# A change to a kernel

A Trainium2 kernel in raw Bass. Each change is traced through the code before it is run; then its result is given, and at the end why.

## The inputs

From the reference program:

~~~python
kernel_name = 'mk_perceiver_d1_seqx_r8_638a38'
~~~

The reference program's inputs, by name, type and shape:

~~~text
x: float32 [128, 32, 256]
ctx_1024: float32 [128, 257, 128]
L0_xattn_Wq: float32 [256, 2048]
L0_xattn_Wk: float32 [128, 2048]
L0_xattn_Wv: float32 [128, 2048]
L0_xattn_Wo: float32 [2048, 256]
L0_xattn_gq: float32 [128]
L0_xattn_gk: float32 [128]
L0_attn_mu_x: float32 [256]
L0_attn_Wx1: float32 [256, 160]
L0_attn_Wx2: float32 [5, 32, 256]
L0_attn_Wr: float32 [256, 128]
L0_attn_Ww1: float32 [256, 64]
L0_attn_Ww2: float32 [64, 128]
L0_attn_bw: float32 [128]
L0_attn_Wk: float32 [256, 128]
L0_attn_Wv: float32 [256, 256]
L0_attn_Wg: float32 [256, 256]
L0_attn_bonus: float32 [32, 4]
L0_attn_gn_w: float32 [8]
L0_attn_gn_b: float32 [8]
L0_attn_Wo: float32 [256, 256]
L0_ffn_w_gate: float32 [1024, 256]
L0_ffn_w_up: float32 [1024, 256]
L0_ffn_w_down: float32 [256, 1024]
~~~

## The kernel

This version passes the check below. Parts that the changes do not touch are left out, as marked.

~~~python
from contextlib import ExitStack
import concourse.bass as bass
from concourse import mybir
F32=mybir.dt.float32; F32R=mybir.dt.float32r; BF16=mybir.dt.bfloat16; I32=mybir.dt.int32
ACT=mybir.ActivationFunctionType; ALU=mybir.AluOpType; AX=mybir.AxisListType
P=128
MAGIC = 12582912.0
EPS = 1e-5
def new_semaphore(nc, held, name):
    held.append(nc.alloc_semaphore(name))
    return held[-1]
def ge(eng, sem, val):
    if isinstance(val, int) and val <= 0: return
    eng.wait_ge(sem, val)
def wait_apart(eng, mark, const, *waits):
    for sem, val in waits:
        ge(eng, sem, val)
    if const is None:
        eng.memset(mark, 0.0)
    else:
        eng.tensor_tensor(mark, const, const, ALU.mult)
def make_identity(eng, ident, sem):
    eng.memset(ident[:, :], 0.0).then_inc(sem, 1)
# ... lines 24 to 30 stand in the diff
    GROUPS = B // 4
    HALF = 4 * P
    CH = N // 2
    with ExitStack() as st:
        sb = lambda n, s, d: st.enter_context(nc.sbuf_tensor(n, s, d))
        pb = lambda n, s, d: st.enter_context(nc.psum_tensor(n, s, d))
        sem = lambda n: new_semaphore(nc, held, n)
        ident = sb("kn_ident", [P, P], F32)
        wk_hi = sb("kn_wk_hi", [P, N], F32R)
        wk_lo = sb("kn_wk_lo", [P, N], F32R)
        rows = [sb(f"kn_rows{i}", [P, 8, C], F32) for i in range(2)]
        ct_hi = [sb(f"kn_ct_hi{i}", [P, HALF], F32R) for i in range(2)]
        ct_lo = [sb(f"kn_ct_lo{i}", [P, HALF], F32R) for i in range(2)]
# ... lines 44 to 51 left out
        rk = [sb(f"kn_rk{i}", [P, 8 * H], F32) for i in range(2)]
# ... lines 53 to 63 left out
        rows_loaded = [sem(f"rows_loaded{i}") for i in range(2)]
# ... lines 65 to 67 left out
        ct_turned, hi_ready, lo_ready = sem("ct_turned"), sem("hi_ready"), sem("lo_ready")
        keys_ready, s_ready, g_ready = sem("keys_ready"), sem("s_ready"), sem("g_ready")
        half_ready, ssq_ready = sem("half_ready"), sem("ssq_ready")
# ... lines 71 to 76 stand in the diff
        SQUARES = [u for u in UNITS if u[0] == "S"]
        HALVED = [UNITS[n] for n in (0, 1, 2, 4, 5, 6)]
# ... lines 79 to 94 left out
        def _(sp):
            sp.dma_start(wk[:, :], wk_dram).then_inc(wk_loaded, 16)
            def load_rows(i, s):
                g = 2 * i + s
                ge(sp, ct_turned, 2 * g - 2)
                ge(sp, twice_ready, 2 * g - 2)
# ... lines 101 to 106 stand in the diff
                for half in range(2):
                    dst = rk_dram[bass.ds(4 * g, 4), :, half * P:(half + 1) * P].rearrange("b h s -> (b h) s")
                    sp.dma_start(dst, rkT[s][4 * half * H:4 * (half + 1) * H, :]).then_inc(rkt_stored[s], 16)
            load_rows(0, 0)
            load_rows(0, 1)
            sp.dma_start(wq[:, :, :], wq_dram.rearrange("(a p) n -> p a n", p=P)).then_inc(wq_loaded, 16)
            sp.dma_start(wv[:, :], wv_dram).then_inc(wvo_loaded, 16)
# ... lines 114 to 124 stand in the diff
            sp.dma_start(rk_dram[:, :, 2 * P:2 * P + 1], rk[0][0:B, 0:H].rearrange("p (h o) -> p h o", o=1),
                         allow_slow_non_contiguous=True).then_inc(stray_stored, 16)
            sp.wait_ge(stray_stored, 16)
            sp.wait_ge(wvo_loaded, 32)
# ... lines 129 to 134 stand in the diff
            def turn(m, j, loads):
                s, half = (j // 2) % 2, j % 2
                if half == 0:
                    pe.wait_ge(rows_loaded[s], loads)
                ge(pe, hi_ready, m)
                ge(pe, lo_ready, m)
                for k in range(4):
                    t = pe.transpose(turned[:, k * P:(k + 1) * P], rows[s][:, 4 * half + k, :], ident[:, :])
# ... lines 143 to 151 left out
            def project(i, j):
                m = 4 * i + j
                pe.wait_ge(hi_ready, m + 1)
                pe.wait_ge(lo_ready, m + 1)
                for n, (kind, k, c) in enumerate(UNITS):
                    hi, lo = (x[j % 2][:, k * P:(k + 1) * P] for x in (ct_hi, ct_lo))
# ... lines 158 to 163 left out
            def project_stray(m):
                pe.wait_ge(hi_ready, m + 1)
                pe.wait_ge(lo_ready, m + 1)
# ... lines 167 to 183 left out
            def turn_rk(g, s):
                pe.wait_ge(step_ready, 4 * g + 4)
                ge(pe, rkt_copied, g)
                pe.transpose(rk_turned[:, :], rk[s][:, :], ident[:, :]).then_inc(rkt_ready, 1)
# ... lines 188 to 214 left out
            turn_rk(2 * i + 1, 1)
        @block.scalar
# ... lines 217 to 224 stand in the diff
                s, half = (j // 2) % 2, j % 2
                if half == 0:
                    act.wait_ge(rows_loaded[s], loads)
                ge(act, twice_ready, m)
                act.activation(rows_hi[:, :], rows[s][:, 4 * half, :], ACT.Copy).then_inc(rows_hi_ready, 1)
# ... lines 230 to 239 left out
            def copy_rkt(g, s, stored):
                act.wait_ge(rkt_ready, g + 1)
                ge(act, rkt_stored[s], stored)
                act.activation(rkT[s][:, :], rk_turned[:, :], ACT.Copy).then_inc(rkt_copied, 1)
# ... lines 244 to 250 stand in the diff
                    if j == 0 and not first:
# ... lines 252 to 261 left out
                        squares(m, j, q)
# ... lines 263 to 269 stand in the diff
                act.activation(gram_hi[:, c * CH:(c + 1) * CH], keys[(c + 2) % 3][:, :], ACT.Copy).then_inc(gram_hi_ready, 1)
            act.wait_ge(eps_ready, 1)
            body(0, True)
            with act.Fori(1, GROUPS // 2 - 1) as i:
                body(i)
            body(GROUPS // 2 - 1)
            m = HALVES
# ... lines 277 to 280 left out
            roots(GROUPS - 1, 1, 16 * GROUPS)
            roots(GROUPS, 0, 16 * GROUPS + 2, H)
            copy_rkt(GROUPS - 2, 0, 32 * (GROUPS // 2 - 1))
            copy_rkt(GROUPS - 1, 1, 32 * (GROUPS // 2 - 1))
        @block.vector
        def _(dve):
# ... lines 287 to 294 stand in the diff
            def double_rows(m, j):
                s, half = (j // 2) % 2, j % 2
                dve.wait_ge(rows_hi_ready, m + 1)
                dve.scalar_tensor_tensor(out=twice[j % 2][:, :], in0=rows[s][:, 4 * half, :], scalar=2.0,
                                         in1=rows_hi[:, :].bitcast(F32), op0=ALU.mult, op1=ALU.subtract).then_inc(twice_ready, 1)
# ... lines 300 to 329 left out
            def body(i, first=False):
                for j in range(4):
                    m = 4 * i + j
                    weigh(m, j, 0)
                    if not first or j:
                        for n in range(4, 8):
# ... lines 336 to 342 stand in the diff
                    for n in range(4):
                        sums(m, j, n)
                    if j == 0 and not first:
# ... lines 346 to 352 stand in the diff
                dve.wait_ge(gram_hi_ready, c + 1)
                dve.tensor_tensor(gram_lo[:, w], keys[(c + 2) % 3][:, :], gram_hi[:, w].bitcast(F32), ALU.subtract).then_inc(gram_lo_ready, 1)
            body(0, True)
            with dve.Fori(1, GROUPS // 2 - 1) as i:
                body(i)
            body(GROUPS // 2 - 1)
            for n in range(4, 8):
                sums(HALVES - 1, 3, n)
            for c in range(2):
                dve.wait_ge(s_ready, 6 * HALVES + c + 1)
                dve.wait_ge(ms_ready, GROUPS - 1)
                dve.wait_ge(root_ready, GROUPS - 1)
# ... lines 365 to 368 left out
        def _(pool):
            make_identity(pool, ident, ident_ready)
            pool.wait_ge(ident_ready, 2)
            const = ident[0:1, 1:2]
# ... lines 373 to 385 left out
            def inverse_root(g, s, sums, width=8 * H):
                wait_apart(pool, mark[:, 2 * s:2 * s + 1], const, (ssq_ready, sums), (step_ready, 4 * g))
# ... lines 388 to 412 left out
PER = 8
def query_norms(nc, held, x_dram, wq, wq_hi, wq_lo, xT_dram, rq_dram):
    B, SQ, DIM = x_dram.shape
    N = wq_hi.shape[2]
    H = N // P
    PARTS = N // 512
    TILES = B * SQ // P
    x_tok = x_dram.rearrange("b q d -> (b q) d")
    with ExitStack() as st:
        def sb(n, s, d=F32): return st.enter_context(nc.sbuf_tensor("qn_" + n, s, d))
        def pb(n): return st.enter_context(nc.psum_tensor("qn_" + n, [P, 512], F32))
        def sem(n): return new_semaphore(nc, held, "qn_" + n)
        ident, mhalf = sb("ident", [P, P]), sb("mhalf", [P, H])
# ... lines 426 to 429 left out
        xT_hi, xT_lo = ([sb(f"xT_{w}{n}", [P, 2, P], F32R) for n in range(2)] for w in ("hi", "lo"))
# ... lines 431 to 433 left out
        rq = sb("rq", [P, TILES, H])
# ... lines 435 to 437 left out
        ident_ready, const_ready = sem("ident_ready"), sem("const_ready")
# ... lines 439 to 464 left out
        def _(pe):
# ... lines 466 to 471 left out
            def queries(t, c):
# ... lines 473 to 477 left out
                for a in range(2):
                    hi, lo = xT_hi[t % 2][:, a, :], xT_lo[t % 2][:, a, :]
# ... lines 480 to 528 left out
        def _(dve):
# ... lines 530 to 553 left out
            for c in range(PARTS):
# ... lines 555 to 558 left out
                dve.tensor_tensor(wq_lo[:, :, r], wq[:, :, r], wq_hi[:, :, r].bitcast(F32), ALU.subtract).then_inc(wlo_ready, 1)
# ... lines 560 to 567 left out
        def _(pool):
            make_identity(pool, ident, ident_ready)
            pool.wait_ge(const_ready, 1)
# ... lines 571 to 579 left out
            def inverse_root(t):
# ... lines 581 to 584 left out
                pool.tensor_tensor(rq[:, t, :], ms[:, :], mhalf[:, :], ALU.pow).then_inc(rq_ready, 1)
# ... lines 586 to 591 left out
            pool.wait_ge(rq_ready, 2 * TILES)
            for b in range(4):
# ... lines 594 to 600 stand in the diff
    H = N // P
    SBS = B // PER
    TOK = PER * SQ
    QUADS = B // 4
    W = SKV + 1
    SCALE = float(P) ** -0.5
    x_tok = x_dram.rearrange("b q d -> (b q) d")
    x1_tok = x1_dram.rearrange("b q d -> (b q) d")
    with ExitStack() as st:
        def sb(n, s, d, stack=st): return stack.enter_context(nc.sbuf_tensor("ca_" + n, s, d))
        def pb(n, s, d, stack=st): return stack.enter_context(nc.psum_tensor("ca_" + n, s, d))
        def sem(n): return new_semaphore(nc, held, "ca_" + n)
        with weights as sw:
            wqT = sb("wqT", [P, H, 2 * P], F32, sw)
            wkT, wvT = sb("wkT", [P, H, P], F32, sw), sb("wvT", [P, H, P], F32, sw)
            gq, gk, gain = sb("gq", [P, 1], F32, sw), sb("gk", [P, 1], F32, sw), sb("gain", [P, 1], F32, sw)
# ... lines 617 to 628 left out
            def _(sp):
                sp.dma_start(gq[:, :], gq_dram.rearrange("(p a) -> p a", a=1)).then_inc(gains_loaded, 16)
                sp.dma_start(gk[:, :], gk_dram.rearrange("(p a) -> p a", a=1)).then_inc(gains_loaded, 16)
# ... lines 632 to 671 left out
            def _(act):
                for n, (kind, k) in enumerate(STEPS):
# ... lines 674 to 685 left out
                    act.activation(out, b[:, :], ACT.Copy).then_inc(act_done, 1)
            @block.vector
            def _(dve):
# ... lines 689 to 692 left out
                for n, (kind, k) in enumerate(STEPS):
# ... lines 694 to 698 left out
                    if kind == "qk":
                        dve.wait_ge(act_done, by("act", n))
                        hi, lo = (w[:, k // 4, 4 * (k % 4):4 * (k % 4) + 4, :].rearrange("p h i -> p (h i)")
                                  for w in (qk_hi, qk_lo))
                        dve.tensor_tensor(lo, b[:, :], hi.bitcast(F32), ALU.subtract).then_inc(dve_done, 1)
                    if kind == "vo":
                        dve.wait_ge(act_done, by("act", n))
                        hi, lo = (w[:, 2 * k:2 * k + 2, :].rearrange("p h i -> p (h i)") for w in (vo_hi, vo_lo))
                        dve.tensor_tensor(lo, b[:, :], hi.bitcast(F32), ALU.subtract).then_inc(dve_done, 1)
        stray = sb("stray", [P, C], F32)
        stray_hi, stray_lo = sb("stray_hi", [P, B], F32R), sb("stray_lo", [P, B], F32R)
        xT = [sb(f"xT{n}", [P, 2, 2, TOK], F32R) for n in range(2)]
        rq_rows = [sb(f"rq_rows{n}", [P, 2, 4, 4], F32) for n in range(2)]
        u_hi, u_lo = sb("u_hi", [P, PER, 4, 4 * SQ], F32R), sb("u_lo", [P, PER, 4, 4 * SQ], F32R)
# ... lines 713 to 719 stand in the diff
        pl = [sb(f"pl{n}", [P, 4, 4], F32) for n in range(2)]
        ps_hi, ps_lo = ([sb(f"ps_{w}{n}", [16, P], F32R) for n in range(2)] for w in ("hi", "lo"))
        ps_diag = [sb(f"ps_diag{n}", [P, P], F32R) for n in range(2)]
        vs_rows = [sb(f"vs_rows{n}", [P, 2, DIM], F32R) for n in range(2)]
        oT_hi, oT_lo = ([sb(f"oT_{w}{n}", [P, H, P], F32R) for n in range(2)] for w in ("hi", "lo"))
        xres = [sb(f"xres{n}", [P, DIM], F32) for n in range(2)]
        x1 = [sb(f"x1_{n}", [P, DIM], F32) for n in range(2)]
# ... lines 727 to 729 left out
        b_ctx, b_val = pb("b_ctx", [P, 512], F32), pb("b_val", [P, 512], F32)
# ... lines 731 to 739 left out
        const_ready, diag_ready = sem("const_ready"), sem("diag_ready")
        vs_ready, vshi_ready, vslo_ready = sem("vs_ready"), sem("vshi_ready"), sem("vslo_ready")
        vs_stored = [sem(f"vs_stored{n}") for n in range(4)]
        rows_loaded = [sem(f"rows_loaded{n}") for n in range(4)]
# ... lines 744 to 750 stand in the diff
        p_turned, phi_ready, plo_ready, pshi_ready, pslo_ready = (sem(n) for n in ("p_turned", "phi_ready", "plo_ready", "pshi_ready", "pslo_ready"))
        val_ready, ohi_ready, olo_ready, out_ready, x1_ready = (sem(n) for n in ("val_ready", "ohi_ready", "olo_ready", "out_ready", "x1_ready"))
        mark = sb("mark", [1, 16], F32)
        def cell(column):
            return mark[:, column:column + 1]
        block = st.enter_context(nc.Block())
        ROUNDS = SBS // 2
        def live(b, n=B):
            return not isinstance(b, int) or 0 <= b < n
# ... lines 760 to 789 left out
        def u_pair(w, odd, n):
            half = slice(n % 2 * 2 * SQ, (n % 2 + 1) * 2 * SQ)
            cells = w[:, n // 2 * 2:n // 2 * 2 + 2, :, half].rearrange("p r c x -> p (r c) x") if odd else w[:, :, n // 2, half]
# ... lines 793 to 795 left out
        def u_batch(w, bb, g):
            n = bb % PER
            return w[:, 2 * g + n % 2, n // 2, :] if bb // PER % 2 else w[:, n, g, :]
# ... lines 799 to 808 stand in the diff
                    src = rk_dram[bass.ds(b, 1), hh:H:4, 0:SKV]
                    sp.dma_start(rk[n][hh * SQ:(hh + 1) * SQ, :, :], src.broadcast_to((SQ, 4, SKV))).then_inc(rk_loaded[n], 16)
            def load_x(i, n):
                ge(sp, u_ready, PER * (i - 1))
                sp.dma_start(xT[n][:, :, :, :].rearrange("p w a t -> p (w a t)").bitcast(F32),
                             xT_dram[bass.ds(i, 1), :, :, :, :, :].rearrange("i p w a t q -> p (i w a t q)")).then_inc(xT_loaded[n], 16)
            def load_rq(i, n):
                ge(sp, sc_used, 4 * PER * (i - 1))
                sp.dma_start(rq_rows[n][:, :, :, :].rearrange("p t g b -> p (t g b)"),
                             rq_dram[bass.ds(i, 1), :, :].rearrange("i p n -> p (i n)")).then_inc(rq_loaded[n], 16)
            def store_stray(Q, n):
                sp.wait_ge(pshi_ready, Q + 1)
                sp.wait_ge(pslo_ready, Q + 1)
                for w, tile in enumerate((ps_hi[n], ps_lo[n])):
                    sp.dma_start(ps_dram[bass.ds(Q, 1), w, :, :, :].rearrange("o c g x -> (o c g) x"), tile[:, :].bitcast(F32)).then_inc(ps_stored[n], 16)
            def load_stray(Q, n, done):
# ... lines 825 to 828 left out
                for w in range(2):
                    sp.dma_start(vs_rows[n][w * 64:(w + 1) * 64, 0, :].bitcast(F32),
                                 vs_dram[0, bass.ds(4 * Q, 4), :, :].rearrange("b h d -> (b h) d")).then_inc(ps_loaded[n], 16)
                sp.dma_start(vs_rows[n][0:64, 1, :].bitcast(F32), vs_dram[1, bass.ds(4 * Q, 4), :, :].rearrange("b h d -> (b h) d")).then_inc(ps_loaded[n], 16)
                sp.wait_ge(ps_stored[n], done)
                for w in range(2):
                    for c in range(4):
                        src = ps_dram[bass.ds(Q, 1), w, c, :, :].rearrange("o g (h q) -> (o g h) q", q=SQ)
# ... lines 837 to 842 stand in the diff
                for k in last_values(b):
                    n = next(n for n, (k0, k1) in enumerate(VS_SETS) if k0 <= k < k1)
                    for w, ready in enumerate((vshi_ready, vslo_ready)):
                        sp.wait_ge(ready, k + 1)
                        sp.dma_start(vs_dram[w, :, 2 * k:2 * k + 2, :].rearrange("b h d -> b (h d)"), vs_tiles[k][w].bitcast(F32)).then_inc(vs_stored[n], 16)
                if bb % PER == 3 and live(b):
                    i = 2 * r + bb // PER
# ... lines 850 to 853 left out
                if bb % 4 == 2 and live(quad(bb, r) - 1, QUADS):
# ... lines 855 to 858 left out
                    sp.dma_start(xres[n][:, :], x_tok[bass.ds(Q * P, P), :]).then_inc(xres_loaded[n], 16)
                if bb % 4 == 3 and live(quad(bb, r) - 1, QUADS):
                    load_stray(quad(bb, r) - 1, (bb // 4 + 1) % 2, 32 * (2 * r + (bb // 4 - 1) // 2 + 1))
                if bb % 4 == 0 and live(quad(bb, r) - 3, QUADS):
                    Q, n = quad(bb, r) - 3, (bb // 4 + 1) % 2
                    sp.wait_ge(x1_ready, Q + 1)
                    sp.dma_start(x1_tok[bass.ds(Q * P, P), :], x1[n][:, :]).then_inc(x1_stored[n], 16)
# ... lines 866 to 873 stand in the diff
            run(sp, slot)
# ... lines 875 to 877 left out
        def _(pe):
# ... lines 879 to 883 left out
            def queries(bank, n, x, odd):
                for k in range(2):
                    h = 2 * n + k
                    for a in range(2):
                        mm = triple(bank[:, k * TOK:(k + 1) * TOK], (qk_hi[:, a, h, :], qk_lo[:, a, h, :]),
                                    (x_columns(x, 0, a, odd), x_columns(x, 1, a, odd)), a == 0, a == 1)
                mm.then_inc(u_ready, 1)
            def queries_ahead(b, bb, r, n):
# ... lines 892 to 916 stand in the diff
                ge(pe, sc_used, 4 * b + g - 1)
                triple(b_sc[g % 2][:, 0:W], (u_batch(u_hi, bb, g), u_batch(u_lo, bb, g)), (cT_hi[n][:, :], cT_lo[n][:, :])).then_inc(sc_ready, 1)
            def turn_p(b, bb):
                pe.wait_ge(norm_ready, b + 1)
                if isinstance(b, int) and b == 0:
# ... lines 922 to 951 left out
            def slot(b, bb, r):
# ... lines 953 to 959 left out
                if live(b):
# ... lines 961 to 975 stand in the diff
                    outputs(Q, (bb - 6) // 4 % 2, (bb - 6) % 4, 2 * r + (bb - 6) // 8 + 1)
# ... lines 977 to 981 left out
            pe.transpose(b_out[:, 0:B], stray[0:B, :], ident[0:B, 0:B]).then_inc(stray_turned, 1)
            pe.wait_ge(xT_loaded[0], 16)
            for n in range(H // 2):
                if n == 3:
# ... lines 986 to 992 stand in the diff
        def _(act):
            def values_hi(k):
                act.wait_ge(vs_ready, k + 1)
                act.activation(vs_tiles[k][0], b_p[k % 2][:, :], ACT.Copy).then_inc(vshi_ready, 1)
# ... lines 997 to 1006 stand in the diff
                for k in last_values(b)[0:2]:
                    values_hi(k)
                if live(b - 2):
                    ge(act, val_ready, b - 2)
                    vs_free(act, b - 2, (None, 0, None, None))
# ... lines 1012 to 1019 stand in the diff
                    Q, n = quad(bb - 5, r), (bb - 5) // 4 % 2
                    if live(Q, QUADS):
                        act.wait_ge(pl_turned, Q + 1)
                        ge(act, ps_stored[n], 32 * (2 * r + (bb - 5) // 8))
                        act.activation(ps_hi[n][:, :], b_ctx[0:16, 2 * P:3 * P], ACT.Copy).then_inc(pshi_ready, 1)
# ... lines 1025 to 1030 left out
                if live(b - 2):
# ... lines 1032 to 1036 left out
                    act.activation(oT_hi[q][:, :, c * SQ:(c + 1) * SQ], b_val[:, :].rearrange("p (h q) -> p h q", q=SQ), ACT.Copy)\
                        .then_inc(ohi_ready, 1)
            act.wait_ge(stray_turned, 1)
# ... lines 1040 to 1046 stand in the diff
            def values_lo(k):
                dve.wait_ge(vshi_ready, k + 1)
                dve.tensor_tensor(vs_tiles[k][1], b_p[k % 2][:, :], vs_tiles[k][0].bitcast(F32), ALU.subtract).then_inc(vslo_ready, 1)
            def queries(bank, odd, n, done):
# ... lines 1051 to 1062 stand in the diff
                    vs_free(dve, b, (2, None, 3, None))
                waits = [(sc_ready, 4 * b + g + 1)]
                if g == 0:
                    waits += [(rk_loaded[n], 64 * ((b - n) // 2 + 1) if isinstance(b, int) else 32 * (b - n) + 64), (p_turned, 2 * b - 6)]
                if g == 0 and bb % PER == 0:
                    waits += [(rq_loaded[i], 16 * (r + 1))]
                wait_apart(dve, cell(g + 4 * (bb % 2)), None, *waits)
# ... lines 1070 to 1081 left out
            def slot(b, bb, r):
# ... lines 1083 to 1085 left out
                if (bb - 10) % 4 == 0:
                    Q, n = quad(bb - 10, r), (bb - 10) // 4 % 2
                    if live(Q, QUADS):
# ... lines 1089 to 1091 left out
                        dve.tensor_tensor(x1[n][:, :], b_out[:, 0:DIM], xres[n][:, :], ALU.add).then_inc(x1_ready, 1)
# ... lines 1093 to 1104 left out
                if live(b - 2):
                    ge(dve, val_ready, b - 2)
                    vs_free(dve, b - 2, (None, 0, None, None))
                    for k in range(2):
                        dve.wait_ge(phi_ready, 2 * (b - 2) + k + 1)
                        dve.tensor_tensor(pT_lo[:, k, :], b_p[k][:, :], pT_hi[:, k, :].bitcast(F32), ALU.subtract).then_inc(plo_ready, 1)
                if bb % PER:
                    queries_lo()
                Q = quad(bb - 5, r)
# ... lines 1114 to 1121 stand in the diff
                    n = (bb - 5) // 4 % 2
                    ge(dve, ps_stored[n], 32 * (2 * r + (bb - 5) // 8))
                    dve.tensor_tensor(ps_lo[n][:, :], b_ctx[0:16, 2 * P:3 * P], ps_hi[n][:, :].bitcast(F32), ALU.subtract).then_inc(pslo_ready, 1)
# ... lines 1125 to 1129 left out
                if live(b - 2):
                    out_lo(b - 2, bb - 2, r)
# ... lines 1132 to 1144 stand in the diff
            const = ident[0:1, 1:2]
            def split_rows(b, bb):
                n = bb % 4
                wait_apart(pool, cell(8 + n), const, (rows_loaded[n], 16 * ((b - n) // 4 + 1) if isinstance(b, int) else 4 * (b - n) + 16), (val_ready, b - 3))
                pool.tensor_scalar(row_hi[n][:, :, :], rows[n][:, :, :], 1.0, None, ALU.mult).then_inc(split_ready, 1)
# ... lines 1150 to 1157 stand in the diff
                if live(b - 1):
                    m, c, n = (bb - 1) % 2, (bb - 1) % 4, (bb - 1) // 4 % 2
# ... lines 1160 to 1167 left out
                if live(b + 1):
                    last_key(b + 1, bb + 1)
# ... lines 1170 to 1176 stand in the diff
                wg_dram, bonus_dram, gw_dram, gb_dram, wo_dram, x2_dram, ff_dram, ff_cols, ff_scale):
    B, SQ, DIM = x1_dram.shape
    NMIX, RLO = wx2_dram.shape[0:2]
    NH, HQK = bonus_dram.shape
    DK, DV, GLO = wr_dram.shape[1], wv_dram.shape[1], ww1_dram.shape[1]
# ... lines 1182 to 1184 left out
    T = 4
    GROUPS = SQ // T
    TOK = T * B
    ORDER = [1, 0, 2, 3, 4]
    with ExitStack() as st:
        def sb(n, s, d=F32): return st.enter_context(nc.sbuf_tensor("tm_" + n, s, d))
        def pb(n, w=512): return st.enter_context(nc.psum_tensor("tm_" + n, [P, w], F32))
        def sem(n): return new_semaphore(nc, held, "tm_" + n)
        ident = sb("ident", [P, P])
        wx1 = sb("wx1", [P, 2, NMIX * RLO])
        wx2, wx2l = sb("wx2", [P, DIM]), sb("wx2l", [RLO, DIM])
        wr, wk, wv, wg = sb("wr", [P, 2, DK]), sb("wk", [P, 2, DK]), sb("wv", [P, 2, DV]), sb("wg", [P, 2, DV])
        ww1, ww2 = sb("ww1", [P, 2, GLO]), sb("ww2", [GLO + 1, DK])
        wo = sb("wo", [P, 2, DIM])
# ... lines 1199 to 1207 left out
        xT = [sb(f"xT{n}", [P, 2, B + TOK]) for n in range(2)]
# ... lines 1209 to 1212 left out
        rk = [sb(f"rk{n}", [P, T, 2 * DK]) for n in range(2)]
# ... lines 1214 to 1234 left out
        ident_ready, const_ready = sem("ident_ready"), sem("const_ready")
# ... lines 1236 to 1249 left out
        def live(j):
            return 0 <= j < GROUPS
# ... lines 1252 to 1299 left out
        def _(pe):
# ... lines 1301 to 1381 left out
            def turn_weight(n):
# ... lines 1383 to 1385 left out
                for a in range(2):
                    ge(pe, cols_ready, 2 * (n - 1) + a + 1)
                    out = b_o[a][:, :].bitcast(BF16)
                    for r in range(8):
                        half, col = (r // 4, (r % 4) * DIM + a * P) if n < 2 else (r % 2, (4 * a + r // 2) * P)
# ... lines 1391 to 1812 left out
def feed_forward(nc, held, x2_dram, wgT, wuT, wdT, wscale, had_dram, out_dram):
    B, SQ, DIM = x2_dram.shape
# ... lines 1815 to 1817 left out
    TILES = SQ
    with ExitStack() as st:
        def sb(n, s, d=F32, stack=st): return stack.enter_context(nc.sbuf_tensor("ff_" + n, s, d))
        def pb(n, w=512, stack=st): return stack.enter_context(nc.psum_tensor("ff_" + n, [P, w], F32))
        def sem(n): return new_semaphore(nc, held, "ff_" + n)
        ident = sb("ident", [P, P])
# ... lines 1824 to 1844 left out
        had_loaded, id_ready, const_ready, had_ready = (sem(n) for n in ("had_loaded", "id_ready", "const_ready", "had_ready"))
# ... lines 1846 to 1855 left out
        def cell(column):
            return mark[:, column:column + 1]
        block = st.enter_context(nc.Block())
        QN, SM = 6, 5
        def live(t):
            return not isinstance(t, int) or 0 <= t < TILES
# ... lines 1862 to 2092 left out
        def _(pool):
            const = mhalf[0:1, 0:1]
# ... lines 2095 to 2106 left out
            def inverse_std(t, n):
                wait_apart(pool, cell(4 + n % 4), const, (mv_ready, t + 1), (quant, QN * (t - 4) + 4))
# ... lines 2109 to 2117 left out
            make_identity(pool, ident, id_ready)
            pool.wait_ge(const_ready, 1)
# ... lines 2120 to 2122 left out
def perceiver_layer(nc, x, ctx, wq, wk, wv, wo, gq, gk, mu, wx1, wx2, wr, ww1, ww2, bw, twk, twv, twg, bonus, gn_w, gn_b, two,
                    w_gate, w_up, w_down, hadamard, out):
# ... lines 2125 to 2130 stand in the diff
    rq = nc.dram_tensor("query_norms", [B // PER, P, PER * heads // 4], F32).ap()
    vs = nc.dram_tensor("last_values", [2, B, heads, DIM], F32).ap()
    ps = nc.dram_tensor("last_weights", [B // 4, 2, 4, heads // 4, 4 * SQ], F32).ap()
    held = []
    N = wk.shape[1]
    with ExitStack() as st:
        qk_hi, qk_lo = (st.enter_context(nc.sbuf_tensor(n, [P, 2, heads, P], F32R)) for n in ("qk_hi", "qk_lo"))
        vo_hi, vo_lo = (st.enter_context(nc.sbuf_tensor(n, [P, heads, DIM], F32R)) for n in ("vo_hi", "vo_lo"))
        ident = st.enter_context(nc.sbuf_tensor("ca_ident", [P, P], F32))
        weights = ExitStack()
# ... lines 2141 to 2151 stand in the diff
    held = []
    with ExitStack() as st:
# ... lines 2154 to 2156 left out
        time_mixing(nc, held, x1, mu, wx1, wx2, wr, ww1, ww2, bw, twk, twv, twg, bonus, gn_w, gn_b, two, x2, (w_gate, w_up, w_down), ff_cols, ff_scale)
        feed_forward(nc, held, x2, *ff_cols, ff_scale, hadamard, out)
# ... lines 2159 to 2162 left out
def kernel(**inputs):
# ... lines 2164 to 2171 left out
    rows = _np.arange(128)
# ... lines 2173 to 2175 left out
    for name, a in arrays.items():
        args.append(nc.dram_tensor(name, a.shape, _mybir.dt.from_np(a.dtype), kind="ExternalInput").ap())
    args.append(nc.dram_tensor("out_0_dram", arrays["in_x_dram"].shape, _mybir.dt.float32, kind="ExternalOutput").ap())
# ... lines 2179 to 2181 left out
~~~

## The check

Each version is built for the chip and then run in the instruction-level simulator with its race detector on. The run must end, and the outputs must be finite and agree with the reference within bounds. A version can fail by a data race, a semaphore race, a deadlock, NaN or inf, wrong values, a read of memory that it has not written, or a refusal by the build. The simulator fills memory that was never written with NaN and refuses most reads of bytes that still belong to an earlier tile.

## Change 1, to the kernel above

~~~diff
--- before.py
+++ after.py
@@ -24,7 +24,7 @@
     eng.wait_ge(sem, 1)
     eng.affine_select(out=ident[:, :], in_=ident[:, :], compare_op=ALU.not_equal, fill=1.0,
                       base=0, pattern=[[-1, P]], channel_multiplier=1).then_inc(sem, 1)
-def key_norms(nc, held, ctx_dram, wk_dram, rk_dram, wq_dram, wv_dram, wo_dram, wq, wk, wv, wo):
+def key_norms(nc, held, ctx_dram, wk_dram, rk_dram, ct_dram, wq_dram, wv_dram, wo_dram, wq, wk, wv, wo):
     B, SKV, C = ctx_dram.shape
     N = wk_dram.shape[1]
     H = N // P
@@ -71,6 +71,7 @@
         ms_ready, rkt_ready, rkt_copied = sem("ms_ready"), sem("rkt_ready"), sem("rkt_copied")
         rkt_stored = [sem(f"rkt_stored{i}") for i in range(2)]
         stray_stored = sem("stray_stored")
+        ct_stored = [sem(f"ct_stored{i}") for i in range(2)]
         wq_loaded, wvo_loaded = sem("wq_loaded"), sem("wvo_loaded")
         HALVES = 2 * GROUPS
         UNITS = [("G", 0, 0), ("S", 1, 0), ("S", 1, 1), ("S", 2, 0), ("G", 0, 1), ("S", 2, 1), ("S", 3, 0), ("S", 3, 1)]
@@ -101,6 +102,13 @@
                 for b in range(4):
                     src = ctx_dram[bass.ds(4 * g + b, 1), 0:2 * P, :].rearrange("b (h p) c -> p (b h) c", p=P)
                     sp.dma_start(rows[s][:, 2 * b:2 * b + 2, :], src).then_inc(rows_loaded[s], 16)
+            def store_columns(i, s):
+                for half in range(2):
+                    m = 4 * i + 2 * s + half
+                    for w, (tile, ready) in enumerate(((ct_hi[half], hi_ready), (ct_lo[half], lo_ready))):
+                        sp.wait_ge(ready, m + 1)
+                        sp.dma_start(ct_dram[bass.ds(2 * m, 2), w, :, :].rearrange("b c k -> c b k"),
+                                     tile[:, :].rearrange("p (b k) -> p b k", b=2).bitcast(F32)).then_inc(ct_stored[half], 16)
             def store_rk(i, s):
                 g = 2 * i + s
                 sp.wait_ge(rkt_copied, g + 1)
@@ -114,11 +122,14 @@
             sp.dma_start(wo[:, :, :], wo_dram.rearrange("(h p) n -> p h n", p=P)).then_inc(wvo_loaded, 16)
             with sp.Fori(0, GROUPS // 2 - 1) as i:
                 for s in range(2):
+                    store_columns(i, s)
                     load_rows(i + 1, s)
                     store_rk(i, s)
+            store_columns(GROUPS // 2 - 1, 0)
             sp.wait_ge(ct_turned, 2 * (GROUPS - 2) + 2)
             sp.wait_ge(twice_ready, 2 * (GROUPS - 2) + 2)
             sp.dma_start(rows[0][0:B, 0, :], ctx_dram[:, 2 * P, :]).then_inc(rows_loaded[0], 16)
+            store_columns(GROUPS // 2 - 1, 1)
             for s in range(2):
                 store_rk(GROUPS // 2 - 1, s)
             sp.wait_ge(step_ready, 4 * GROUPS + 4)
@@ -129,6 +140,7 @@
             sp.wait_ge(wq_loaded, 16)
             for s in range(2):
                 sp.wait_ge(rkt_stored[s], 16 * 2 * (GROUPS // 2))
+                sp.wait_ge(ct_stored[s], 32 * (HALVES // 2))
         @block.tensor
         def _(pe):
             pe.wait_ge(ident_ready, 2)
@@ -217,8 +229,9 @@
         def _(act):
             act.wait_ge(wk_loaded, 16)
             act.activation(wk_hi[:, :], wk[:, :], ACT.Copy).then_inc(w_hi_ready, 1)
-            def split_hi(m, j):
+            def split_hi(m, i, j):
                 act.wait_ge(ct_turned, m + 1)
+                ge(act, ct_stored[j % 2], 32 * (2 * i + j // 2))
                 ge(act, keys_ready, 8 * (m - 1))
                 act.activation(ct_hi[j % 2][:, :], turned[:, :], ACT.Copy).then_inc(hi_ready, 1)
             def split_rows(m, j, loads):
@@ -244,7 +257,7 @@
             def body(i, first=False):
                 for j in range(4):
                     m = 4 * i + j
-                    split_hi(m + 1, j + 1)
+                    split_hi(m + 1, i, j + 1)
                     if not isinstance(m, int) or m + 1 < HALVES:
                         split_rows(m + 1, (j + 1) % 4, 64 * (i + (j + 1) // 4) + 64)
                     squares(m, j, 0)
@@ -263,7 +276,7 @@
             for c in range(2):
                 act.wait_ge(wk_turned, c + 1)
                 act.activation(sqS[c][:, :], keys[c][:, :], ACT.Copy).then_inc(wkT_ready, 1)
-            split_hi(0, 0)
+            split_hi(0, 0, 0)
             split_rows(0, 0, 64)
             for c in range(2):
                 act.wait_ge(gram_filled, c + 1)
@@ -287,8 +300,9 @@
             dve.memset(eps[:, :], 1e-5).then_inc(eps_ready, 1)
             dve.wait_ge(w_hi_ready, 1)
             dve.tensor_tensor(wk_lo[:, :], wk[:, :], wk_hi[:, :].bitcast(F32), ALU.subtract).then_inc(w_lo_ready, 1)
-            def split_lo(m, j):
+            def split_lo(m, i, j):
                 dve.wait_ge(hi_ready, m + 1)
+                ge(dve, ct_stored[j % 2], 32 * (2 * i + j // 2))
                 ge(dve, keys_ready, 8 * (m - 1))
                 dve.tensor_tensor(ct_lo[j % 2][:, :], turned[:, :], ct_hi[j % 2][:, :].bitcast(F32),
                                   ALU.subtract).then_inc(lo_ready, 1)
@@ -336,7 +350,7 @@
                             sums(m - 1, (j - 1) % 4, n)
                     if not isinstance(i, int):
                         sums_g[0] = 2 * i + j // 2 - 1
-                    split_lo(m + 1, j + 1)
+                    split_lo(m + 1, i, j + 1)
                     if not isinstance(m, int) or m + 1 < HALVES:
                         double_rows(m + 1, (j + 1) % 4)
                     weigh(m, j, 1)
@@ -346,7 +360,7 @@
                         rough_inverse(2 * i - 1)
                     if j == 2:
                         rough_inverse(2 * i)
-            split_lo(0, 0)
+            split_lo(0, 0, 0)
             double_rows(0, 0)
             for c in range(2):
                 w = slice(c * CH, (c + 1) * CH)
@@ -594,7 +608,7 @@
                 for h in range(4):
                     src = rq[b * SQ:(b + 1) * SQ, :, :].rearrange("p t (g h) -> p t g h", h=4)[:, :, :, h]
                     pool.tensor_copy(rq_rows[h * SQ:(h + 1) * SQ, :, :, b], src).then_inc(rows_ready, 1)
-def cross_attention(nc, held, x_dram, ctx_dram, wq, wk, wv, wo, qk_hi, qk_lo, vo_hi, vo_lo, gq_dram, gk_dram, rk_dram, xT_dram, rq_dram, vs_dram, ps_dram, x1_dram, weights, ident):
+def cross_attention(nc, held, x_dram, ctx_dram, wq, wk, wv, wo, qk_hi, qk_lo, vo_hi, vo_lo, gq_dram, gk_dram, rk_dram, ct_dram, xT_dram, rq_dram, vs_dram, ps_dram, x1_dram, weights, ident):
     B, SQ, DIM = x_dram.shape
     SKV, C = ctx_dram.shape[1:]
     N = wk.shape[1]
@@ -713,7 +727,7 @@
         rows = [sb(f"rows{n}", [P, 2, C], F32) for n in range(4)]
         row_hi, row_lo = ([sb(f"row_{w}{n}", [P, 2, C], F32R) for n in range(4)] for w in ("hi", "lo"))
         rk = [sb(f"rk{n}", [P, 4, SKV], F32) for n in range(2)]
-        cT_hi, cT_lo = ([sb(f"cT_{w}{n}", [P, W], F32R) for n in range(2)] for w in ("hi", "lo"))
+        cT_hi, cT_lo = ([sb(f"cT_{w}{n}", [P, W], F32R) for n in range(4)] for w in ("hi", "lo"))
         sc = [sb(f"sc{n}", [P, 4, SKV], F32) for n in range(4)]
         top, low, den, rden = ([sb(f"{w}{n}", [P, 4], F32) for n in range(2)] for w in ("top", "low", "den", "rden"))
         pT_hi, pT_lo = sb("pT_hi", [P, 2, 512], F32R), sb("pT_lo", [P, 2, 512], F32R)
@@ -744,7 +758,7 @@
         rk_loaded, xT_loaded, rq_loaded, ps_stored, ps_loaded, xres_loaded, x1_stored = \
             ([sem(f"{w}{n}") for n in range(2)] for w in ("rk_loaded", "xT_loaded", "rq_loaded", "ps_stored", "ps_loaded", "xres_loaded", "x1_stored"))
         u_ready, uhi_ready, ulo_ready = sem("u_ready"), sem("uhi_ready"), sem("ulo_ready")
-        c_turned, chi_ready, clo_ready, cs_ready = sem("c_turned"), sem("chi_ready"), sem("clo_ready"), sem("cs_ready")
+        ct_loaded, cs_ready = [sem(f"ct_loaded{n}") for n in range(4)], sem("cs_ready")
         pl_ready, pl_turned = sem("pl_ready"), sem("pl_turned")
         sc_ready, sc_used, low_ready, exp_ready = sem("sc_ready"), sem("sc_used"), sem("low_ready"), sem("exp_ready")
         rden_ready, norm_ready, split_ready = sem("rden_ready"), sem("norm_ready"), sem("split_ready")
@@ -799,10 +813,13 @@
         @block.sync
         def _(sp):
             def load_rows(b, n):
-                ge(sp, c_turned, b - 3)
                 ge(sp, split_ready, 2 * b - 6)
                 sp.dma_start(rows[n][:, :, :], ctx_dram[bass.ds(b, 1), 0:2 * P, :].rearrange("b (a p) c -> p (b a) c", p=P))\
                     .then_inc(rows_loaded[n], 16)
+            def load_ct(b, n):
+                ge(sp, sc_ready, 4 * b - 12)
+                for w, tile in enumerate((cT_hi[n], cT_lo[n])):
+                    sp.dma_start(tile[:, 0:2 * P].bitcast(F32), ct_dram[bass.ds(b, 1), w, :, :].rearrange("b c k -> c (b k)")).then_inc(ct_loaded[n], 16)
             def load_rk(b, n):
                 ge(sp, sc_used, 4 * b - 4)
                 for hh in range(4):
@@ -837,6 +854,7 @@
                         sp.dma_start(ps_diag[n][w * 64 + c * H:w * 64 + (c + 1) * H, c * SQ:(c + 1) * SQ].bitcast(F32), src).then_inc(ps_loaded[n], 16)
             def slot(b, bb, r):
                 if live(b + 2):
+                    load_ct(b + 2, (bb + 2) % 4)
                     load_rows(b + 2, (bb + 2) % 4)
                 if live(b + 1):
                     load_rk(b + 1, (bb + 1) % 2)
@@ -866,8 +884,10 @@
             sp.dma_start(stray[0:B, :], ctx_dram[:, 2 * P, :]).then_inc(stray_loaded, 16)
             load_x(0, 0)
             load_rq(0, 0)
+            load_ct(0, 0)
+            load_rk(0, 0)
             load_rows(0, 0)
-            load_rk(0, 0)
+            load_ct(1, 1)
             load_rows(1, 1)
             load_x(1, 1)
             sp.wait_ge(diag_ready, 2)
@@ -892,25 +912,16 @@
                 odd = next_odd(bb)
                 if n == 0:
                     pe.wait_ge(xT_loaded[odd], 16 * (r + bb // PER + 1))
-                if n == PER - 1:
-                    pe.wait_ge(clo_ready, b + 2)
-                else:
+                if n != PER - 1:
                     pe.wait_ge(ulo_ready, pairs_before(b, bb))
                 queries(pair_bank(n), n, xT[odd], odd)
-            def turn_ctx(b, bb):
-                n = bb % 4
-                pe.wait_ge(rows_loaded[n], 16 * ((b - n) // 4 + 1) if isinstance(b, int) else 4 * (b - n) + 16)
-                for a in range(2):
-                    mm = pe.transpose(b_ctx[:, a * P:(a + 1) * P], rows[n][:, a, :], ident[:, :])
-                mm.then_inc(c_turned, 1)
             def turn_last(Q, n):
                 pe.wait_ge(pl_ready, 4 * Q + 4)
                 pe.transpose(b_ctx[0:16, 2 * P:3 * P], pl[n][:, :, :].rearrange("p c g -> p (c g)"), ident[:, :]).then_inc(pl_turned, 1)
             def scores(b, bb, g):
-                n = bb % 2
+                n = bb % 4
                 if g == 0:
-                    pe.wait_ge(chi_ready, b + 1)
-                    pe.wait_ge(clo_ready, b + 1)
+                    pe.wait_ge(ct_loaded[n], 32 * ((b - n) // 4 + 1) if isinstance(b, int) else 8 * (b - n) + 32)
                     pe.wait_ge(cs_ready, 2 * b + 2)
                 if bb % PER == 0:
                     pe.wait_ge(ulo_ready, b + 2 * g + 2)
@@ -961,15 +972,12 @@
                     scores(b, bb, 2)
                     scores(b, bb, 3)
                 Q = quad(bb - 6, r)
-                ge(pe, clo_ready, b + 1 if live(b) else B)
                 if bb % PER == 0 and live(b):
                     ge(pe, ulo_ready, pairs_before(b, bb))
                 if bb % 4 == 2 and live(Q, QUADS):
                     pe.wait_ge(pslo_ready, Q + 1)
                 if bb % 4 == 1 and live(quad(bb - 5, r), QUADS):
                     turn_last(quad(bb - 5, r), (bb - 5) // 4 % 2)
-                if live(b + 1):
-                    turn_ctx(b + 1, bb + 1)
                 for k in last_values(b)[2:4]:
                     values_last(k)
                 if live(Q, QUADS):
@@ -986,7 +994,6 @@
                     pe.wait_ge(stray_split, 2)
                 ge(pe, ulo_ready, n - 3)
                 queries(b_u0[n % 4], n, xT[0], 0)
-            turn_ctx(0, 0)
             pe.wait_ge(ulo_ready, H // 2)
             run(pe, slot)
         @block.scalar
@@ -997,10 +1004,6 @@
             def queries(bank, odd, n, done):
                 act.wait_ge(u_ready, done)
                 act.activation(u_pair(u_hi, odd, n), bank[:, :].rearrange("p (h b q) -> p h b q", h=2, b=PER), ACT.Copy).then_inc(uhi_ready, 1)
-            def ctx_hi(b, bb):
-                act.wait_ge(c_turned, b + 1)
-                ge(act, sc_ready, 4 * b - 4)
-                act.activation(cT_hi[bb % 2][:, 0:2 * P], b_ctx[:, 0:2 * P], ACT.Copy).then_inc(chi_ready, 1)
             def slot(b, bb, r):
                 for k, n in enumerate(pairs_ahead(b - 1, bb - 1)):
                     queries(pair_bank(n), next_odd(bb - 1), n, b - 1 + PER + k)
@@ -1012,8 +1015,6 @@
                     for k in range(2):
                         act.wait_ge(p_turned, 2 * (b - 2) + k + 1)
                         act.activation(pT_hi[:, k, :], b_p[k][:, :], ACT.Copy).then_inc(phi_ready, 1)
-                if live(b + 1):
-                    ctx_hi(b + 1, bb + 1)
                 for k in last_values(b)[2:4]:
                     values_hi(k)
                 if bb % 4 == 1:
@@ -1040,7 +1041,6 @@
             act.activation(stray_hi[:, :], b_out[:, 0:B], ACT.Copy).then_inc(stray_split, 1)
             for n in range(H // 2):
                 queries(b_u0[n % 4], 0, n, n + 1)
-            ctx_hi(0, 0)
             run(act, slot)
         @block.vector
         def _(dve):
@@ -1051,12 +1051,6 @@
                 dve.wait_ge(uhi_ready, done)
                 dve.tensor_tensor(u_pair(u_lo, odd, n), bank[:, :].rearrange("p (h b q) -> p h b q", h=2, b=PER), u_pair(u_hi, odd, n).bitcast(F32),
                                   ALU.subtract).then_inc(ulo_ready, 1)
-            def ctx_lo(b, bb):
-                n = bb % 2
-                dve.wait_ge(chi_ready, b + 1)
-                ge(dve, sc_ready, 4 * b - 4)
-                dve.tensor_tensor(cT_lo[n][:, 0:2 * P], b_ctx[:, 0:2 * P], cT_hi[n][:, 0:2 * P].bitcast(F32), ALU.subtract)\
-                    .then_inc(clo_ready, 1)
             def scaled(b, bb, r, g):
                 n, i = bb % 2, bb // PER % 2
                 if g == 0:
@@ -1114,8 +1108,6 @@
                 last = bb % 4 == 1 and live(Q, QUADS)
                 if last:
                     dve.wait_ge(pshi_ready, Q + 1)
-                if live(b + 1):
-                    ctx_lo(b + 1, bb + 1)
                 for k in last_values(b)[2:4]:
                     values_lo(k)
                 if last:
@@ -1132,13 +1124,12 @@
             for w in ps_diag:
                 dve.memset(w[:, :].bitcast(F32), 0.0).then_inc(diag_ready, 1)
             for w in (cT_hi, cT_lo):
-                for n in range(2):
+                for n in range(4):
                     dve.memset(w[n][:, W - 1:W].bitcast(F32), 0.0).then_inc(const_ready, 1)
             dve.wait_ge(stray_split, 1)
             dve.tensor_tensor(stray_lo[:, :], b_out[:, 0:B], stray_hi[:, :].bitcast(F32), ALU.subtract).then_inc(stray_split, 1)
             for n in range(H // 2):
                 queries(b_u0[n % 4], 0, n, n + 1)
-            ctx_lo(0, 0)
             run(dve, slot)
         @block.gpsimd
         def _(pool):
@@ -1150,8 +1141,8 @@
                 pool.wait_ge(split_ready, 2 * b + 1)
                 pool.tensor_tensor(row_lo[n][:, :, :], rows[n][:, :, :], row_hi[n][:, :, :].bitcast(F32), ALU.subtract).then_inc(split_ready, 1)
             def last_key(b, bb):
-                n = bb % 2
-                wait_apart(pool, cell(12 + n), const, (sc_ready, 4 * b - 4))
+                n = bb % 4
+                wait_apart(pool, cell(12 + n), const, (sc_ready, 4 * b - 12))
                 for w, s in ((cT_hi, stray_hi), (cT_lo, stray_lo)):
                     pool.tensor_copy(w[n][:, 2 * P:2 * P + 1], s[:, bass.ds(b, 1)].bitcast(F32)).then_inc(cs_ready, 1)
             def slot(b, bb, r):
@@ -1170,7 +1161,7 @@
                 if live(b):
                     split_rows(b, bb)
             pool.wait_ge(stray_split, 2)
-            pool.wait_ge(const_ready, 4)
+            pool.wait_ge(const_ready, 8)
             last_key(0, 0)
             run(pool, slot)
 def time_mixing(nc, held, x1_dram, mu_dram, wx1_dram, wx2_dram, wr_dram, ww1_dram, ww2_dram, bw_dram, wk_dram, wv_dram,
@@ -2125,6 +2116,7 @@
     B, SQ, DIM = x.shape
     heads = wk.shape[1] // P
     rk = nc.dram_tensor("key_norms", [B, heads, (ctx.shape[1] + 3) // 4 * 4], F32).ap()
+    ct = nc.dram_tensor("context_columns", [B, 2, P, 2 * P], F32).ap()
     x1 = nc.dram_tensor("x_after_attention", [B, SQ, DIM], F32).ap()
     x2 = nc.dram_tensor("x_after_mixing", [B, SQ, DIM], F32).ap()
     xT = nc.dram_tensor("normed_columns", [B // PER, P, 2, 2, PER * SQ // P, P], F32).ap()
@@ -2141,11 +2133,11 @@
         wq_raw = weights.enter_context(nc.sbuf_tensor("wq_raw", [P, 2, N], F32))
         wk_raw, wv_raw = (weights.enter_context(nc.sbuf_tensor(n, [P, N], F32)) for n in ("wk_raw", "wv_raw"))
         wo_raw = weights.enter_context(nc.sbuf_tensor("wo_raw", [P, heads, DIM], F32))
-        key_norms(nc, held, ctx, wk, rk, wq, wv, wo, wq_raw, wk_raw, wv_raw, wo_raw)
+        key_norms(nc, held, ctx, wk, rk, ct, wq, wv, wo, wq_raw, wk_raw, wv_raw, wo_raw)
         with ExitStack() as sq:
             wq_hi, wq_lo = (sq.enter_context(nc.sbuf_tensor(n, [P, 2, N], F32R)) for n in ("wq_hi", "wq_lo"))
             query_norms(nc, held, x, wq_raw, wq_hi, wq_lo, xT, rq)
-        cross_attention(nc, held, x, ctx, wq_raw, wk_raw, wv_raw, wo_raw, qk_hi, qk_lo, vo_hi, vo_lo, gq, gk, rk, xT, rq, vs, ps, x1, weights, ident)
+        cross_attention(nc, held, x, ctx, wq_raw, wk_raw, wv_raw, wo_raw, qk_hi, qk_lo, vo_hi, vo_lo, gq, gk, rk, ct, xT, rq, vs, ps, x1, weights, ident)
     nc.all_engine_barrier()
     nc.clear_and_free_semaphores(held)
     nc.all_engine_barrier()
~~~

### Trace

1. Hunks in order.
- `key_norms` gains `ct_dram`.
- New semaphores `ct_stored[0..1]`.
- SP gains `store_columns(i, s)`: it reads `ct_hi[half]` and `ct_lo[half]` and writes `ct_dram[2m:2m+2, w]`, adding 16 per DMA.
- The SP loop calls it before `load_rows` and `store_rk`. The tail calls it twice, and final waits follow.
- ACT `split_hi(m, i, j)` and DVE `split_lo(m, i, j)` wait on `ct_stored[j % 2]`; their callers pass `i`.
- `cross_attention` gains `ct_dram`; `cT_hi` and `cT_lo` go from 2 to 4 buffers each; `ct_loaded[0..3]` replaces `c_turned`, `chi_ready` and `clo_ready`.
- SP gains `load_ct`; `load_rows` loses its `c_turned` wait; the prologue is reordered.
- PE loses `turn_ctx` and the `clo_ready` waits, and `scores` uses `bb % 4`. ACT loses `ctx_hi`, DVE loses `ctx_lo`.
- Memsets run over 4 buffers; `last_key` uses `bb % 4`, cells 12 to 15 and 4b-12; `const_ready` goes to 8.
- The top level adds the DRAM tensor `context_columns` `[B, 2, P, 2P]`.

2. Is the stored layout the one read back? `turn` puts `rows[s][:, 4 * half + k, :]` in columns `k*128`. The row index is `(b h)`, so half 0 holds batches 0 and 1 of the group, with 256 columns each in `(h p)` order. With m = 4i+2s+half and g = 2i+s, the first batch is 4g+2*half = 2m, matching `bass.ds(2 * m, 2)`. `load_ct` reads `c (b k)` as 128 by 256, in key order. The shapes and the order agree.

3. Are the `ct_stored` counts right? Each `(m, half)` store adds 32. Buffer parity `j % 2` before m = 4i+j needs (m - j%2)/2 = 2i + j//2 earlier stores. For m=1 that is 0, for m=2 it is 1 (32), for m=4 called as i=0, j=4 it is 2 (64). On the stray, i = GROUPS/2-1 and j=4 give 32*GROUPS, the same total as the final wait `32 * (HALVES // 2)`. The number is exact, so every store of that parity must really have been issued by then.

4. Can DVE's wait be met by the hi store of its own m? `split_lo(m)` first waits `hi_ready >= m+1`, and ACT gave that only after waiting for the same 32*k. The threshold has therefore been passed before the new store can begin; there is no ambiguity here.

5. Does the SP queue issue those stores in time? Program order of the loop for i=0:
- `store_columns(0,0)`: m=0 and m=1, waits `hi_ready`/`lo_ready` 1, then 2.
- `load_rows(1,0)`: waits `ct_turned` 2 and `twice_ready` 2.
- `store_rk(0,0)`: `sp.wait_ge(rkt_copied, g + 1)`, i.e. 1.
- `store_columns(0,1)`: m=2 and m=3.
- `load_rows(1,1)`, `store_rk(0,1)`.
The store of m=2 thus sits behind `rkt_copied >= 1`.

6. Who gives `rkt_copied` its first increment, and when? Only `copy_rkt` on ACT does, through `.then_inc(rkt_copied, 1)`. Its calls inside `body` are in left-out lines, but the printed tail fixes their lag. After `body(GROUPS // 2 - 1)`, ACT runs `copy_rkt(GROUPS - 2, 0, ...)` and `copy_rkt(GROUPS - 1, 1, ...)`. With i = GROUPS/2-1 these are groups 2i and 2i+1, so that `body(i)` copied neither. The PE tail likewise ends with `turn_rk(2 * i + 1, 1)`. The printed guard `if j == 0 and not first:` on ACT fits work for earlier groups starting in the next body. Group 0 is therefore copied in `body(1)`, not in `body(0, True)`.

7. Did the old code tolerate that lag? `load_rows(1,1)` also sat behind `store_rk(0,0)`, but it feeds group 3, m=6, first split in `body(1)` at j=1. A copy at j=0 of `body(1)` comes before that. It worked because nothing ACT needed in `body(0)` lay behind `store_rk(0,0)`.

8. Now ACT in `body(0, True)`:
- j=0: `split_hi(1, 0, 1)` waits `ct_stored[1]` 0, no wait.
- j=1: `split_hi(2, 0, 2)` waits `ct_stored[0] >= 32`, met by m=0's two DMAs.
- j=2: `split_hi(3, 0, 3)` waits `ct_stored[1] >= 32`, met by m=1.
- j=3: `split_hi(4, 0, 4)` waits `ct_stored[0] >= 64`, which needs m=2's stores.
Those come from `store_columns(0,1)`, which SP reaches only after `rkt_copied >= 1`. ACT gives that only in `body(1)`, after this `split_hi(4)`. ACT waits for SP and SP waits for ACT. Nothing else increments `ct_stored[0]`, so it stays at 32.

9. Could timing avoid the cycle? Both edges are program order plus a semaphore, independent of DMA speed. DVE's `split_lo(4)` stops too, on `hi_ready >= 5`; PE's `project` of m=4 then has no columns. A middle trip has the same shape: `split_hi(4i+4)` needs m=4i+2, held behind the copy of group 2i. On the last trip SP is outside the loop, and both `store_columns` calls precede `store_rk(GROUPS // 2 - 1, s)`.

10. The cross-attention half, briefly. `load_ct(b)` waits `sc_ready` 4b-12 = 4(b-4)+4, all four scores of the previous owner of the slot. `ct_loaded[n]` at b=4, n=0 is 64, two loads of 32; the loop form 8(b-n)+32 also gives 64. `load_rows` keeps `split_ready` 2b-6 = 2(b-4)+2, Pool's last read of that slot, and PE no longer reads `rows`. `last_key` touches only column 256, `load_ct` 0 to 255, the memset 257. `const_ready` 8 = 2*4, and cell 15 is inside `mark` `[1, 16]`.

11. Removing `pe.wait_ge(clo_ready, b + 2)` at n = PER-1 leaves the bank of `pair_bank(7)` without that wait. `pair_bank` is left out, so its bank reuse cannot be settled here. The four added `[P, 258]` fp32 buffers cost about 4.1 KB per partition; the total cannot be formed. The bank question is not reached if step 8 holds.

12. Weighing: the cycle in step 8 arises in the first kernel phase on every schedule, ahead of the unresolved bank question. Its one inferred link is the copy lag, which the ACT and PE tails both support. The run is expected to stop with ACT at `ct_stored[0] >= 64` and SP at `rkt_copied >= 1`: a deadlock.

Verdict before the run: it deadlocks (chance of passing: 6 in 100).

### Result

The version deadlocked.

~~~text
DeadlockException: Deadlock detected!
simulate(): machine quiescent with 40 timeline(s) still parked — deadlock:
  core 0 I-1279: parked on SemWait { wait: SyncWait { sync_type: semaphore, id: 131, ant_name: Some("ct_stored0"), wait_mode: sem_ge_imm, wait_value: Some(64), wait_reg: None }, receive_overhead_ns: 4 }
  core 0 I-1778: parked on SemWait { wait: SyncWait { sync_type: semaphore, id: 118, ant_name: Some("hi_ready"), wait_mode: sem_ge_imm, wait_value: Some(5), wait_reg: None }, receive_overhead_ns: 11 }
  core 0 I-20907: parked on SemWait { wait: SyncWait { sync_type: semaphore, id: 127, ant_name: Some("rkt_copied"), wait_mode: sem_ge_reg, wait_value: None, wait_reg: Some("SP_tmp_143") }, receive_overhead_ns: 0 }
  core 0 I-2264: parked on SemWait { wait: SyncWait { sync_type: semaphore, id: 121, ant_name: Some("s_ready"), wait_mode: sem_ge_imm, wait_value: Some(19), wait_reg: None }, receive_overhead_ns: 8 }
  core 0 I-537: parked on SemWait { wait: SyncWait { sync_type: semaphore, id: 121, ant_name: Some("s_ready"), wait_mode: sem_ge_imm, wait_value: Some(19), wait_reg: None }, receive_overhead_ns: 29 }
[cut]
~~~

## Trying a fix

Step 8 found this fault: `ct_stored0` waits for 64, `hi_ready` for 5, and SP's register wait is `rkt_copied`. Both column stores of a trip must precede its key-norm stores; the likely later copy of group 2i+1 calls for a lag of one whole trip.

~~~diff
--- before.py
+++ after.py
@@ -121,14 +121,19 @@
             sp.dma_start(wv[:, :], wv_dram).then_inc(wvo_loaded, 16)
             sp.dma_start(wo[:, :, :], wo_dram.rearrange("(h p) n -> p h n", p=P)).then_inc(wvo_loaded, 16)
-            with sp.Fori(0, GROUPS // 2 - 1) as i:
+            for s in range(2):
+                store_columns(0, s)
+                load_rows(1, s)
+            with sp.Fori(1, GROUPS // 2 - 1) as i:
                 for s in range(2):
                     store_columns(i, s)
                     load_rows(i + 1, s)
-                    store_rk(i, s)
+                    store_rk(i - 1, s)
             store_columns(GROUPS // 2 - 1, 0)
             sp.wait_ge(ct_turned, 2 * (GROUPS - 2) + 2)
             sp.wait_ge(twice_ready, 2 * (GROUPS - 2) + 2)
             sp.dma_start(rows[0][0:B, 0, :], ctx_dram[:, 2 * P, :]).then_inc(rows_loaded[0], 16)
+            store_rk(GROUPS // 2 - 2, 0)
             store_columns(GROUPS // 2 - 1, 1)
+            store_rk(GROUPS // 2 - 2, 1)
             for s in range(2):
                 store_rk(GROUPS // 2 - 1, s)
~~~

SP's trip i now waits only for the copies that ACT likely makes in `body(i)`, so the column stores needed by later splits no longer sit behind future work. Each group is still stored once, and all totals stay. The old cross-attention waits that change 1 removed, `clo_ready` above all, may have protected `b_p` or the bank of `pair_bank(7)`; left-out lines decide that. This hidden second fault is the main risk, with cells 14 and 15 a smaller one. Chance of passing: 70 in 100.

The patched version passed the check.

The pass confirms that the lag of one trip cures the deadlock; the patched version was not run on a chip. In the forecast, "waits only for the copies" is false: trip i also waits on `hi_ready`, `lo_ready`, `ct_turned` and `twice_ready`. That ACT copies these groups in `body(i)` was a guess at left-out lines. The patch gives up issuing a group's key-norm stores in its own trip.

## Why change 1 failed

SP issues in program order, so a wait in `store_rk` holds back every later store on that queue, those that ACT waits for included. The printed queue order and semaphore counts close the cycle, given that ACT makes the first copy of `copy_rkt` only after `split_hi(4, 0, 4)`; the lines that would show this are left out. Before the change, nothing that ACT needed in its first body stood behind `store_rk(0, 0)`. A chip would hang too, since these waits are unsatisfiable; it was not run there.

The trace in hindsight. Steps 3, 5 and 8 decided it, and they hold. Step 6 rested on left-out lines for the calls of `copy_rkt` inside `body`; it inferred the lag from the printed tail, and SP parked on `rkt_copied` bears this out.

Step 11 left the bank of `pair_bank(7)` and the SBUF total open. The failing version was built and ran, which settles the space. The patched version also lacks the `clo_ready` waits that change 1 removed, and it passed with the race detector on, so the simulator found no fault there.

To carry over. When new DMAs are added to an in-order queue and an engine is made to wait for them, list the waits that stand before them on that queue, and check that none needs, directly or through another engine, an instruction that the waiting engine runs only after its own wait, especially where a result is handed over one loop trip late.
